# A change to a kernel

A Trainium2 kernel in raw Bass. Each change is traced through the code before it is run; then its result is given, and at the end why.

## The inputs

From the reference program:

~~~python
kernel_name = 'mk_seq_postln_d2_jaxref_r4_7ae0bc'
~~~

The reference program's inputs, by name, type and shape:

~~~text
L0_attn_x: float32 [2, 1024, 512]
L0_attn_cos: float32 [1024, 32]
L0_attn_sin: float32 [1024, 32]
L0_attn_Wq: float32 [512, 512]
L0_attn_Wk: float32 [512, 512]
L0_attn_Wv: float32 [512, 512]
L0_attn_Wo: float32 [512, 512]
L0_ffn_gate_up_packed: int32 [2816, 64]
L0_ffn_gate_up_scales: float16 [4, 2816]
L0_ffn_down_packed: int32 [512, 176]
L0_ffn_down_scales: float16 [11, 512]
L1_attn_Wq: float32 [32, 512]
L1_attn_Wk: float32 [32, 512]
L1_attn_Wog: float32 [512, 512]
L1_attn_Wig: float32 [512, 512]
L1_attn_Wo: float32 [512, 512]
L1_attn_g_norm_w: float32 [512]
L1_ffn_router_weight: float32 [512]
L1_ffn_router_bias: float32 [1]
L1_ffn_w1: float32 [512, 2048]
L1_ffn_b1: float32 [2048]
L1_ffn_w2: float32 [2048, 512]
L1_ffn_b2: float32 [512]
~~~

## The kernel

This version passes the check below. Parts that the changes do not touch are left out, as marked.

~~~python
from contextlib import ExitStack
import concourse.bass as bass
from concourse import mybir
F32 = mybir.dt.float32
F32R = mybir.dt.float32r
F16 = mybir.dt.float16
I32 = mybir.dt.int32
U16 = mybir.dt.uint16
ALU = mybir.AluOpType
ACT = mybir.ActivationFunctionType
AX = mybir.AxisListType
ds = bass.ds
P = 128
NB = 2
T = 1024
C = 512
KC = C // P
BLK = 512
TB = BLK // P
NBLK = NB * T // BLK
HEADS = 16
DH = C // HEADS
# ... lines 23 to 53 left out
class Constants:
    def __init__(self, nc, ctx):
        def sb(name, shape, dt=F32):
            return ctx.enter_context(nc.sbuf_tensor(name, shape, dt))
        self.ident = sb("ident", [P, P])
        self.ones = sb("ones", [P, P])
        self.before = sb("before", [P, P])
        self.head_mask = sb("head_mask", [P, P])
        self.upto = sb("upto", [P, P])
# ... lines 63 to 95 left out
class Carried:
    def __init__(self, nc, ctx):
        self.nc = nc
        size = 202 * 1024 + 64
        self.at = aligned(nc.sbuf_base)
        ctx.enter_context(nc.sbuf_tensor("arena", [P, size // 4], F32))
        self.ps = ctx.enter_context(nc.psum_tensor("ps", [P, 8, 512], F32))
        put = self.put
# ... lines 104 to 117 left out
    def put(self, name, shape, at, dt=F32):
        return self.nc.alloc_sbuf_tensor_at(name, shape, dt, offset=self.at + int(at * 1024))
def linear_attention(nc, x_in, xT, wT, gu_packed, gu_scales, dn_packed, dn_scales, dn_parts, carried, const):
    ctx, sems = ExitStack(), []
    ctx.callback(clear_semaphores, nc, sems)
    with ctx:
        def sb(name, shape, dt=F32):
            return ctx.enter_context(nc.sbuf_tensor(name, shape, dt))
        def sem(name):
            sems.append(nc.alloc_semaphore(name))
            return sems[-1]
        put = carried.put
# ... lines 130 to 170 left out
        ps = carried.ps
        KV, SMALL, PROJ, GROUP, ROWS_T = 0, 1, 4, 4, 0
# ... lines 173 to 188 left out
        s_xtl = sem("a_xt_lo_done")
# ... lines 190 to 227 left out
        s_qh = sem("a_q_hi_done")
        s_ql = sem("a_q_lo_done")
        s_y = sem("a_out_projected")
        s_r = sem("a_residual_added")
# ... lines 232 to 235 left out
        s_ft = sem("a_ffn_xt_transposed")
# ... lines 237 to 249 left out
        def _(sp):
# ... lines 251 to 267 left out
            def rows_of(n, tiles, s):
                first, last = TB * n + tiles[0], TB * n + tiles[-1] + 1
# ... lines 270 to 312 left out
        def _(act):
            def x_high(n):
# ... lines 315 to 317 left out
                cols = slice(2 * P, BLK) if n == 0 else slice(0, BLK)
# ... lines 319 to 433 left out
        def _(dve):
# ... lines 435 to 440 left out
            def x_low(n):
                dve.wait_ge(s_xth, n + 1)
                cols = slice(2 * P, BLK) if n == 0 else slice(0, BLK)
# ... lines 444 to 470 left out
            def kv_blocks(b):
                sums = ps[:, KV, 0:KC * (DH + 1)].rearrange("p (g e) -> p g e", g=KC)
                mask = const.head_mask[:, :].rearrange("p (h e) -> p h e", e=DH)
# ... lines 474 to 641 left out
        def _(pe):
# ... lines 643 to 646 left out
            def tile_kv(b, n, weights=(WK, WV)):
                i = NT * b + n
                h, t = n // TB, n % TB
                bank = PROJ + 2 * (n % 2)
# ... lines 651 to 805 left out
class FinishRows:
    def __init__(self, nc, x, y, junk, const, sb, sem):
        self.x, self.y, self.junk, self.const = x, y, junk, const
# ... lines 809 to 816 left out
        self.s_ye = sem("y_copied")
# ... lines 818 to 820 left out
        self.s_r = sem("fresidual_added")
# ... lines 822 to 848 left out
    def statistics(self, dve, b, t):
        dve.wait_ge(self.s_r, TB * b + t + 1)
# ... lines 851 to 854 left out
    def variance(self, dve, b):
# ... lines 856 to 860 left out
        dve.tensor_scalar(self.var[:, :], self.mv[:, :, 1], LN_EPS, None, ALU.add).then_inc(self.s_var, 1)
    def inverse_std(self, pool, b):
        pool.wait_ge(self.s_var, b + 1)
        pool.tensor_tensor(self.rstd[:, :], self.var[:, :], self.const.minus_half[:, :], ALU.pow).then_inc(self.s_rstd, 1)
# ... lines 865 to 871 left out
    def normalise(self, dve, b, t):
# ... lines 873 to 875 left out
        dve.tensor_scalar(x[:, t, :], x[:, t, :], self.mv[:, t, 0:1], self.rstd[:, t:t + 1], ALU.subtract,
                          ALU.mult).then_inc(self.s_out, 1)
HALF = 64
DK = 32
# ... lines 880 to 885 left out
def feed_forward_to_end(nc, carried, dn_packed, dn_parts, wqkT, wogT, wigT, woT, norm_w, router_w, router_b, x3, score,
# ... lines 887 to 889 left out
    with ctx:
        def sb(name, shape, dt=F32):
            return ctx.enter_context(nc.sbuf_tensor(name, shape, dt))
        def sem(name):
            sems.append(nc.alloc_semaphore(name))
            return sems[-1]
        WQK, WIG, WOG, WO = range(4)
        NW = 4
        REP = P // DK
        w_cols = [P, C, C, C]
        put = carried.put
# ... lines 901 to 906 left out
        acc = [[put(f"acc{part}_{i}", [P, BLK], 160 + 4 * part + 2 * i) for i in range(2)] for part in range(2)]
# ... lines 908 to 920 left out
        o_hi = put("o_hi", [P, KC, BLK], 132, F32R)
        o_lo = put("o_lo", [P, KC, BLK], 140, F32R)
        o_f = put("o_f", [P, KC, BLK], 160)
# ... lines 924 to 935 stand in the diff
        soft = put("soft", [P, TB, REP, DK], 194)
        decay = put("decay", [P, 4, TB, DK], 196)
        qx, qs, kx, ks = (put(name, [P, TB, DK], 198 + i / 2) for i, name in enumerate(("qx", "qs", "kx", "ks")))
        k_pair = put("k_pair", [P, TB, 2, DK], 200)
        q_pair = put("q_pair", [P, TB, 2, DK], 201)
# ... lines 941 to 972 left out
        scores = [put("scores0", [P, T], 152), put("scores1", [P, T], 104)]
# ... lines 974 to 985 left out
        row = [sb(f"row{b}", [P, NT8], I32) for b in range(NB)]
# ... lines 987 to 994 left out
        p_st = put("p_st", [P, 2, 6], 150 + 4 / 8)
        p_mv = [put(f"p_mv{i}", [P, 2, 2], 150 + (5 + i) / 8) for i in range(2)]
        p_var = [put(f"p_var{i}", [P, 2], 150 + (7 + i) / 8) for i in range(2)]
# ... lines 998 to 1004 stand in the diff
        LATE_Y = 1
        s_nw = sem("norm_w_loaded")
# ... lines 1007 to 1013 left out
        s_xtl = sem("bxt_lo_done")
# ... lines 1015 to 1026 left out
        s_sp = sem("softplus_done")
        s_sum = sem("gate_sums_done")
        s_dec = sem("decays_done")
# ... lines 1030 to 1043 stand in the diff
        s_ott = sem("o_transposed")
        s_oh = sem("o_hi_done")
        s_ol = sem("o_lo_done")
        s_of = sem("o_joined")
        s_go = sem("go_done")
        s_sg = sem("gsilu_done")
# ... lines 1050 to 1056 left out
        s_r = sem("gresidual_added")
# ... lines 1058 to 1129 left out
        rows = FinishRows(nc, x, y_sb, f_junk, const, sb, sem)
        block = ctx.enter_context(nc.Block())
        LAST = NBLK - 1
# ... lines 1133 to 1138 left out
            return NBLK if j == FRONT_X else None
        def unit(b, j, part):
            return 2 * (IT * b + j) + part
# ... lines 1142 to 1162 stand in the diff
        routed = score[:, TB:TB + NB * NT8]
        def raw(n):
            w = m_raw[n % SLOTS][:, :, :]
# ... lines 1166 to 1174 left out
        def _(sp):
# ... lines 1176 to 1189 left out
            sp.dma_start(w_raw[WQK][:, :, 0:2 * DK], wqkT).then_inc(s_w[WQK], 16)
            sp.dma_start(w_raw[WQK][:, :, 2 * DK:P], wqkT).then_inc(s_w[WQK], 16)
# ... lines 1192 to 1203 left out
            def chunk(n):
# ... lines 1205 to 1208 left out
                elif n == 2:
                    sp.wait_ge(s_su, TB * NBLK)
# ... lines 1211 to 1249 left out
        def _(act):
            def weight_high(i):
                act.wait_ge(s_w[i], 32 if i == WQK else 16)
                act.activation(w_hi[i][:, :, :], w_raw[i][:, :, :], ACT.Copy).then_inc(s_wh, 1)
            def x_high(k, c):
                act.wait_ge(s_tp, KC * (k - 1) + c + 1)
                act.activation(xt_hi[k % 2][:, c, :], ps[:, x_bank(k, c), :], ACT.Copy).then_inc(s_xth, 1)
# ... lines 1257 to 1262 left out
            def first_group(b, j, part):
# ... lines 1264 to 1269 left out
                act.activation(acc[part][u // 2 % 2][:, :], ps[:, FG, :], ACT.Copy, scale=gu_scale[:, part * IT + j, 0:1]).then_inc(s_g0, 1)
# ... lines 1271 to 1276 left out
            def f_high(k):
                act.wait_ge(s_h, k + 1)
                act.wait_ge(s_dn, max(0, k - HS + 1))
                act.activation(f_hi[k % HS][:, :], f_sg[k % 2][:, :], ACT.Copy).then_inc(s_hh, 1)
            def take_qk(n):
                act.wait_ge(s_qk, n + 1)
                act.wait_ge(s_sum, n)
                act.activation(qk_f[:, :], ps[:, qk_bank(n), :], ACT.Copy).then_inc(s_qkf, 1)
            def take_first_tokens():
                act.wait_ge(s_tok, 1)
                act.activation(first_tokens[:, :, :], ps[:, token_bank(0), :].rearrange("p (t f) -> p t f", t=TB)[:, :, 0:2 * DK],
                               ACT.Copy).then_inc(s_tkc, 1)
            def exponentials(n):
                act.wait_ge(s_qx, n + 1)
                act.activation(kx[:, :, :], tokens(n)[:, :, DK:2 * DK], ACT.Exp, scale=-1.0).then_inc(s_ke, 1)
                act.activation(qx[:, :, :], qx[:, :, :], ACT.Exp).then_inc(s_qe, 1)
            def softplus(n):
                act.wait_ge(s_ks, n + 1)
                act.activation(kx[:, :, :], ks[:, :, :], ACT.Exp).then_inc(s_k2, 1)
                act.wait_ge(s_k2, n + 1)
                act.wait_ge(s_tok, n + 1)
                act.activation(soft[:, :, :, :], kx[:, :, :].unsqueeze(2).to_broadcast([P, TB, REP, DK]), ACT.Ln, bias=1.0).then_inc(s_sp, 1)
            def decays(n):
                act.wait_ge(s_sum, n + 1)
                act.wait_ge(s_s, TB * n)
                act.activation(decay[:, :, :, :].rearrange("p a t d -> p (a t d)"), ps[:, qk_bank(n), :], ACT.Exp, scale=-1.0)
                act.activation(grow[:, :, :].rearrange("p t d -> p (t d)"), ps[:, qk_bank(n), 0:P], ACT.Exp)
                act.activation(dec[:, :], ps[:, token_bank(n), D_COL:D_COL + TB], ACT.Exp, scale=-1.0).then_inc(s_dec, 1)
            def take_pairs(n, t):
# ... lines 1306 to 1309 left out
                if i >= 2:
                    act.wait_ge(s_o, i - 1)
                act.activation(pair_t[t % 2][:, :, :].rearrange("d a n -> d (a n)"), ps[0:2 * DK, feature_bank(n, t), 0:2 * P], ACT.Copy).then_inc(s_pt, 1)
            def take_queries(n, t):
                i = TB * n + t
                act.wait_ge(s_ftt, i + 1)
                if n:
# ... lines 1317 to 1336 stand in the diff
                act.wait_ge(s_pl, KC * n)
                if i == 0:
                    act.wait_ge(rows.s_ss, TB * NBLK)
                if n >= 2:
                    act.wait_ge(s_rms, n - 1)
                act.activation(junk_a[:, :], o_tok[:, :], ACT.Square, accum_out=ss[n % 2][:, t:t + 1]).then_inc(s_ss, 1)
            def o_high(n, t):
# ... lines 1344 to 1347 left out
                act.activation(o_hi[:, :, t * P:(t + 1) * P], ps[:, OT, :].rearrange("p (m n) -> p m n", m=KC), ACT.Copy).then_inc(s_oh, 1)
            def silu(n, m):
# ... lines 1350 to 1354 left out
                elif m == 2:
                    act.wait_ge(s_o, TB * n + TB)
# ... lines 1357 to 1359 left out
                act.activation(sg[m][:, :], ps[:, gate_bank(n, m), :], ACT.Silu).then_inc(s_sg, 1)
            def fold_norm_w(chunks_of_c):
                act.wait_ge(s_nw, 16)
                act.wait_ge(s_w[WO], 16)
                for c in chunks_of_c:
                    act.activation(w_hi[WO][:, c, :], w_raw[WO][:, c, :], ACT.Copy, scale=nw[:, c:c + 1]).then_inc(s_fold, 1)
            def p_high(n, m):
                act.wait_ge(s_p, KC * n + m + 1)
                act.wait_ge(s_y, TB * n)
                act.activation(p_hi[:, m, :], sg[m][:, :], ACT.Copy).then_inc(s_ph, 1)
            def upper_half(n):
# ... lines 1371 to 1384 left out
                act.activation(m_hi[n][:, :, :], raw(n), ACT.Copy).then_inc(m_wh, 1)
# ... lines 1386 to 1389 left out
            def take_scores(b, bank):
                act.wait_ge(s_bc, b + 1)
                act.activation(scores[b][:, :].rearrange("p (a n) -> p a n", a=2), ps[:, bank:bank + 2, :], ACT.Copy).then_inc(s_sb, 1)
            def selected_high(b):
                for c in range(KC):
                    act.wait_ge(m_tp, KC * b + c + 1)
                    act.activation(mxt_hi[:, c, :], ps[:, H + c, :], ACT.Copy).then_inc(m_xth, 1)
            for b in range(NBLK):
                for j in range(IT):
# ... lines 1399 to 1420 left out
                    else:
                        act.activation(late_y[:, :], ps[:, LATE_Y, :], ACT.Copy).then_inc(s_ly, 1)
# ... lines 1423 to 1439 left out
            rows.take(act, LAST, 0, ps[:, FY, :], s_dn)
            for n in range(NBLK):
                for t in range(TB):
# ... lines 1443 to 1445 left out
                    if n == 0 and t == 0:
                        for u in range(1, TB):
                            rows.take(act, LAST, u, ps[:, FY + u, :], s_dn)
# ... lines 1449 to 1454 left out
                    elif n == 0 and t == 1:
                        rows.squares(act, LAST, range(2, TB))
                    elif n == 0 and t == 2:
# ... lines 1458 to 1464 stand in the diff
                        square_o(n, t - 1)
                    if n == 0 and t == 3:
                        take_qk(1)
# ... lines 1468 to 1487 left out
                silu(n, 1)
                if n < LAST:
                    decays(n + 1)
# ... lines 1491 to 1497 stand in the diff
                    take_pairs(n + 1, 0)
                p_high(n, 3)
            upper_half(2)
# ... lines 1501 to 1504 left out
            for b in range(NB):
                if b:
                    selected_high(b)
                for j in range(FT + 1):
                    if j < FT:
# ... lines 1510 to 1516 left out
                        act.activation(h_hi[j % HS][:, :], h[j % 2][:, :], ACT.Copy).then_inc(m_hh, 1)
                    if b == 0 and j == 2:
                        pair_weights(1)
                        take_scores(1, MY + 2)
# ... lines 1521 to 1526 left out
            for t in range(TB - 1):
# ... lines 1528 to 1530 left out
                act.activation(m_shift[:, t:t + 1], m_neg[:, t:t + 1], ACT.Copy, scale=m_rstd[:, t:t + 1]).then_inc(m_sf, 1)
# ... lines 1532 to 1535 left out
        def _(dve):
            def x_low(k, c):
                dve.wait_ge(s_xth, KC * (k - 1) + c + 1)
                dve.tensor_tensor(xt_lo[k % 2][:, c, :], ps[:, x_bank(k, c), :], xt_hi[k % 2][:, c, :].bitcast(F32), ALU.subtract).then_inc(s_xtl, 1)
# ... lines 1540 to 1545 left out
            def late_rows(u):
                r = x[LAST][:, TB - 1, :]
                if u == 12:
                    r = x[LAST][:, TB - 2, :]
                    dve.tensor_scalar(r, r, carried.last_mv[:, 0:1], carried.last_rstd[:, :], ALU.subtract, ALU.mult).then_inc(s_late, 1)
                elif u == 9:
                    dve.wait_ge(s_ly, 1)
                    dve.tensor_tensor(r, late_y[:, :], r, ALU.add).then_inc(s_late, 1)
# ... lines 1554 to 1556 left out
                elif u == 11:
# ... lines 1558 to 1561 left out
                    dve.tensor_scalar(carried.late_var[:, :], carried.late_mv[:, 1:2], LN_EPS, None, ALU.add).then_inc(s_late, 1)
                elif u == 15:
                    dve.wait_ge(s_lrstd, 1)
                    dve.tensor_scalar(r, r, carried.late_mv[:, 0:1], carried.late_rstd[:, :], ALU.subtract, ALU.mult).then_inc(s_late, 1)
# ... lines 1566 to 1570 left out
            def groups(b, j, part):
                u = unit(b, j, part)
                a = acc[part][u // 2 % 2]
                for c in range(1, KC):
# ... lines 1575 to 1579 left out
                    dve.scalar_tensor_tensor(out=a[:, :], in0=ps[:, FG + c, :], scalar=gu_scale[:, part * IT + j, c:c + 1],
                                             in1=a[:, :], op0=ALU.mult, op1=ALU.add).then_inc(s_acc, 1)
            def weight_low(i):
                dve.wait_ge(s_wh, i + 1)
                dve.tensor_tensor(w_lo[i][:, :, :], w_raw[i][:, :, :], w_hi[i][:, :, :].bitcast(F32), ALU.subtract).then_inc(s_wl, 1)
# ... lines 1585 to 1591 left out
            def q_shift(n):
# ... lines 1593 to 1596 left out
                dve.tensor_reduce(q_max[:, :], tokens(n)[:, :, 0:DK], AX.X, ALU.max).then_inc(s_qm, 1)
                dve.wait_ge(s_qm, n + 1)
                dve.tensor_tensor(qx[:, :, :], tokens(n)[:, :, 0:DK], q_max[:, :].unsqueeze(2).to_broadcast([P, TB, DK]),
                                  ALU.subtract).then_inc(s_qx, 1)
            def k_plus_one(n):
                dve.wait_ge(s_ke, n + 1)
                dve.tensor_scalar(kx[:, :, :], kx[:, :, :], 1.0, None, ALU.add).then_inc(s_k1, 1)
            def k_inverse(n):
                dve.wait_ge(s_k1, n + 1)
                dve.reciprocal(ks[:, :, :], kx[:, :, :]).then_inc(s_ks, 1)
# ... lines 1607 to 1609 left out
            def q_normalise(n):
                dve.wait_ge(s_qe, n + 1)
                dve.tensor_reduce(q_sum[:, :], qx[:, :, :], AX.X, ALU.add).then_inc(s_qn, 1)
# ... lines 1613 to 1615 left out
                dve.tensor_tensor(qs[:, :, :], qx[:, :, :], q_inv[:, :].unsqueeze(2).to_broadcast([P, TB, DK]), ALU.mult).then_inc(s_qn, 1)
# ... lines 1617 to 1620 left out
            def copies(v):
                return v.unsqueeze(2).to_broadcast([P, TB, REP, DK])
            def key_pairs(n):
                dve.wait_ge(s_dec, n + 1)
                dve.wait_ge(s_qn, 3 * n + 3)
                dve.wait_ge(s_su, TB * n)
                dve.tensor_tensor(k_pair[:, :, 0, :], ks[:, :, :], grow[:, :, :], ALU.mult)
                dve.tensor_tensor(k_pair[:, :, 1, :], ks[:, :, :], decay[:, 1, :, :], ALU.mult)
            def query_pairs(n):
                for a in range(2):
                    half = slice(a * HALF, (a + 1) * HALF)
                    dve.tensor_tensor(q_pair[half, :, a, :], qs[half, :, :], decay[half, 0, :, :], ALU.mult)
# ... lines 1633 to 1652 stand in the diff
                if i >= 2:
# ... lines 1654 to 1677 stand in the diff
                dve.tensor_tensor(o_lo[:, :, t * P:(t + 1) * P], ps[:, OT, :].rearrange("p (m n) -> p m n", m=KC),
                                  o_hi[:, :, t * P:(t + 1) * P].bitcast(F32), ALU.subtract).then_inc(s_ol, 1)
            def mean_square(n):
                dve.wait_ge(s_ss, TB * n + TB)
                dve.wait_ge(s_rms, n)
                dve.tensor_scalar(ms[:, :], ss[n % 2][:, :], 1.0 / C, GLA_EPS, ALU.mult, ALU.add).then_inc(s_ms, 1)
            def gated(n, m):
                k = KC * n + m
                dve.wait_ge(s_sg, k + 1)
                dve.wait_ge(s_of, TB * n + TB)
                dve.tensor_tensor(sg[m][:, :], sg[m][:, :], o_f[:, m, :], ALU.mult).then_inc(s_p, 1)
            def last_p_low(m):
                dve.wait_ge(s_ph, KC * LAST + m + 1)
                dve.tensor_tensor(p_lo[:, m, :], sg[m][:, :], p_hi[:, m, :].bitcast(F32), ALU.subtract).then_inc(s_pll, 1)
            def residual(n, t):
# ... lines 1693 to 1696 left out
                dve.scalar_tensor_tensor(out=x[n][:, t, :], in0=ps[:, y_bank(n, t), :], scalar=rms[n % 2][:, t:t + 1], in1=x[n][:, t, :],
                                         op0=ALU.mult, op1=ALU.add).then_inc(s_r, 1)
                dve.wait_ge(s_r, i + 1)
                dve.memset(filler[:, :], 0.0)
                dve.bn_stats(st[:, t, :], x[n][:, t, :]).then_inc(s_st, 1)
            def variance(n):
# ... lines 1703 to 1707 left out
                dve.tensor_scalar(var[:, :], mv[:, :, 1], LN_EPS, None, ALU.add).then_inc(s_var, 1)
            def normalise(n):
                dve.wait_ge(s_rstd, n + 1)
                for t in range(TB):
                    dve.tensor_scalar(x[n][:, t, :], x[n][:, t, :], mv[:, t, 0:1], rstd[:, t:t + 1], ALU.subtract,
                                      ALU.mult).then_inc(s_out, 1)
            def router(n):
                dve.wait_ge(s_out, TB * n + TB)
                dve.wait_ge(s_sc, n)
                if n == 0:
                    dve.wait_ge(s_rw, 32)
                    dve.wait_ge(rows.s_r, TB * NBLK)
                elif n == 2:
                    dve.wait_ge(s_cnt, 3 * NT8 - 1)
                for t in range(TB):
                    dve.wait_ge(s_dot, TB * n + t)
                    dve.tensor_tensor_reduce(out=router_junk[:, :], in0=x[n][:, t, :], in1=rw_sb[:, :], scale=1.0, scalar=0.0,
                                             op0=ALU.mult, op1=ALU.add, accum_out=dot[:, t:t + 1]).then_inc(s_dot, 1)
                dve.wait_ge(s_dot, TB * n + TB)
                dve.tensor_scalar(score[:, TB + TB * n:TB + TB * (n + 1)], dot[:, :], rb_sb[:, 0:1], None, ALU.add).then_inc(s_sc, 1)
            def lower_half(n):
                dve.wait_ge(m_wh, n + 1)
                dve.tensor_tensor(m_lo[n][:, :, :], raw(n), m_hi[n][:, :, :].bitcast(F32), ALU.subtract).then_inc(m_wl, 1)
            def diagonals(b):
# ... lines 1732 to 1738 left out
                dve.tensor_tensor(diag[b][:, :, :], const.ident[:, :].unsqueeze(1).to_broadcast([P, NT8, P]),
                                  routed[:, tiles].unsqueeze(2).to_broadcast([P, NT8, P]), ALU.mult).then_inc(s_diag, 1)
# ... lines 1741 to 1785 left out
            def selected_residual(b):
# ... lines 1787 to 1789 left out
                for t in range(TB):
                    dve.wait_ge(m_b2, 2 * TB * b + t + 1)
                    dve.scalar_tensor_tensor(out=xsel[b][:, t, :], in0=b2_sb[:, :], scalar=sel[b][:, t, 1:2], in1=xsel[b][:, t, :],
                                             op0=ALU.mult, op1=ALU.add).then_inc(m_b2, 1)
            def add_outputs(b):
                for t in range(TB):
                    dve.wait_ge(m_yt, TB * b + t + 1)
                    dve.wait_ge(m_b2, 2 * TB * b + TB + t + 1)
                    dve.scalar_tensor_tensor(out=xsel[b][:, t, :], in0=ps[:, MY + t, :], scalar=sel[b][:, t, 1:2], in1=xsel[b][:, t, :],
                                             op0=ALU.mult, op1=ALU.add).then_inc(m_r, 1)
# ... lines 1800 to 1802 left out
            def finish_selected(t):
# ... lines 1804 to 1806 left out
                dve.scalar_tensor_tensor(out=x_, in0=ps[:, MY + t, :], scalar=sel[1][:, t, 1:2], in1=x_, op0=ALU.mult, op1=ALU.add).then_inc(m_r, 1)
# ... lines 1808 to 1815 left out
                dve.tensor_scalar(m_var[:, t:t + 1], m_mv[:, t, 1:2], LN_EPS, None, ALU.add).then_inc(m_vr, 1)
                if t < TB - 1:
                    dve.tensor_scalar(m_neg[:, t:t + 1], m_mv[:, t, 0:1], -1.0, None, ALU.mult).then_inc(m_ng, 1)
            def normalise_selected(t):
                x_ = xsel[1][:, t, :]
                dve.wait_ge(m_rs, t + 2)
                dve.tensor_scalar(x_, x_, m_mv[:, t, 0:1], m_rstd[:, t:t + 1], ALU.subtract, ALU.mult).then_inc(m_out, 1)
            dve.memset(counts[:, 1, :], 0.0).then_inc(s_czero, 1)
            for b in range(NBLK):
                for j in range(IT):
# ... lines 1826 to 1847 left out
                    elif b < LAST:
                        if j == ROWS - 1:
                            rows.mean_square(dve, b - 1)
                        elif ROWS <= j < IT - 1:
                            rows.step(dve, b - 1, 2 * (j - ROWS) + 1)
                    elif j >= ROWS_LAST:
                        rows.step(dve, b - 1, 2 * (j - ROWS_LAST) + 1)
# ... lines 1855 to 1862 left out
                    elif b == LAST and j == FRONT_SUMS + 1:
                        key_copies(0)
                        rows.mean_square(dve, b - 1)
            weight_low(WIG)
            for c in range(KC):
# ... lines 1868 to 1879 stand in the diff
                    if n == 0 and t == 3:
                        weight_low(WOG)
                    if n == 1:
                        rows.add_residual(dve, LAST, t)
# ... lines 1884 to 1887 left out
                    if n == 0 and t == 1:
                        rows.mean_square(dve, LAST)
                    if n == LAST:
                        rank(0, 2 + t)
                if n == 1:
                    rows.variance(dve, LAST)
# ... lines 1894 to 1959 left out
            for b in range(NB):
                first, behind = ((0, PLAIN_0), (PLAIN_0, NPL))[b]
# ... lines 1962 to 1979 left out
        def _(pool):
# ... lines 1981 to 2109 left out
            for b in range(NB):
                for j in range(FT):
# ... lines 2112 to 2115 left out
                    pool.tensor_tensor(h_lo[j % HS][:, :], h[j % 2][:, :], h_hi[j % HS][:, :].bitcast(F32), ALU.subtract).then_inc(m_hl, 1)
# ... lines 2117 to 2125 left out
        def _(pe):
# ... lines 2127 to 2131 left out
            def project(b, j, part):
# ... lines 2133 to 2135 left out
                for c in range(KC):
                    if xn is not None:
                        pe.wait_ge(s_xtl, KC * (xn - 1) + c + 1)
# ... lines 2139 to 2147 left out
                    pe.matmul(ps[:, FG + c, :], gu_val[:, o, c, :], xt_hi[b % 2][:, c, :], start=True, stop=False)
                    pe.matmul(ps[:, FG + c, :], gu_val[:, o, c, :], xt_lo[b % 2][:, c, :], start=False, stop=True).then_inc(s_gu, 1)
            def down_tiles(k, tiles):
# ... lines 2151 to 2157 left out
                for t in tiles:
                    if k == 0 and t == LATE_Y:
                        pe.wait_ge(s_ly, 1)
                    if j == 0 and b:
                        pe.wait_ge(rows.s_ye, TB * (b - 1) + t + 1)
# ... lines 2163 to 2165 left out
                    ins.then_inc(s_dn, 1)
            def transpose_x(k, c):
                if k == NBLK + 1:
# ... lines 2169 to 2185 stand in the diff
                    bank_left(unit(LAST, FRONT_QK, 1), 0)
                for c in range(KC):
                    ins = three_products(pe, ps[:, qk_bank(n), :], w_hi[WQK][:, c, :], w_lo[WQK][:, c, :], xt_hi[n % 2][:, c, :], xt_lo[n % 2][:, c, :],
                                         c == 0, c == KC - 1)
# ... lines 2190 to 2196 stand in the diff
                    ins = pe.transpose(ps[:, token_bank(n), t * P:(t + 1) * P], qk_f[:, t * P:(t + 1) * P], const.ident[:, :])
                ins.then_inc(s_tok, 1)
            def gate_sums(n):
# ... lines 2200 to 2203 left out
                for a, m in enumerate((const.within, const.to_half, const.upto, const.before)):
                    pe.matmul(ps[:, qk_bank(n), a * P:(a + 1) * P], m[:, :], soft[:, :, 0, :], start=True, stop=True)
                for t in range(TB):
                    ins = pe.matmul(ps[:, token_bank(n), D_COL + t:D_COL + t + 1], soft[:, t, :, :].rearrange("p r d -> p (r d)"),
                                    const.ones[:, 0:1], start=True, stop=True)
                ins.then_inc(s_sum, 1)
            def transpose_features(n, t):
# ... lines 2211 to 2217 stand in the diff
                elif i == 1:
                    pe.wait_ge(rows.s_ye, TB * NBLK)
                F = feature_bank(n, t)
                pe.transpose(ps[0:2 * DK, F, 0:P], k_pair[:, t, :, :].rearrange("p a d -> p (a d)"), const.ident[:, :])
                pe.transpose(ps[0:2 * DK, F, P:2 * P], q_pair[:, t, :, :].rearrange("p a d -> p (a d)"), const.ident[:, :])
                pe.transpose(ps[:, F, 2 * P:3 * P], q_state[:, t, :, :].rearrange("p r d -> p (r d)"), const.ident[:, :]).then_inc(s_ftt, 1)
# ... lines 2224 to 2250 stand in the diff
                pe.wait_ge(s_ot, i + 1)
                pe.wait_ge(s_ol, i)
                for m in range(KC):
                    ins = pe.transpose(ps[:, OT, m * P:(m + 1) * P], o_tok[:, m * P:(m + 1) * P], const.ident[:, :])
                ins.then_inc(s_ott, 1)
            def gate_x(n, m, chunks_of_c=range(KC)):
                k = KC * n + m
                if n == 0:
                    if m == 0:
                        pe.wait_ge(s_wl, 2)
                    if m < 3:
# ... lines 2262 to 2275 stand in the diff
            def gate_o(n, m):
                if m == 0:
                    pe.wait_ge(s_ol, TB * n + TB)
# ... lines 2279 to 2295 left out
                if c == KC - 1:
                    ins.then_inc(s_y, 1)
            def out_bank_left(n, t):
# ... lines 2299 to 2307 stand in the diff
            def selected_transposes(b):
                pe.wait_ge(s_sel, 16 * TB * (b + 1))
                if b == 0:
                    pe.wait_ge(s_ol, TB * NBLK)
                    pe.wait_ge(s_ot, TB * NBLK)
                    pe.wait_ge(s_s, TB * NBLK)
                for c in range(KC):
                    if b:
                        pe.wait_ge(m_g, FT * b - KC + c + 1)
                    for t in range(TB):
                        ins = pe.transpose(ps[:, H + c, t * P:(t + 1) * P], xsel[b][:, t, c * P:(c + 1) * P], const.ident[:, :])
# ... lines 2319 to 2331 left out
            def down(b, j):
# ... lines 2333 to 2337 left out
                if b == 0 and j == 0:
                    pe.wait_ge(s_sb, NB)
                    pe.wait_ge(s_r, TB * NBLK)
# ... lines 2341 to 2356 left out
                if j == FT - 1:
                    ins.then_inc(m_yt, 1)
            def broadcast_scores(b, bank):
# ... lines 2360 to 2366 stand in the diff
                    ins = pe.matmul(ps[:, bank + a, :], const.ones[:, :], diag[b][:, 4 * a:4 * a + 4, :].rearrange("p a n -> p (a n)"),
                                    start=True, stop=True)
                ins.then_inc(s_bc, 1)
# ... lines 2370 to 2395 left out
            for c in range(KC):
                transpose_x(NBLK + 1, c)
            down_tiles(IT * NBLK - 1, range(TB))
# ... lines 2399 to 2408 stand in the diff
                        gate_x(0, t)
                    else:
                        project_qk(1)
# ... lines 2412 to 2430 left out
                if n < LAST:
                    gate_sums(n + 1)
                if n:
# ... lines 2434 to 2440 stand in the diff
            for t in range(2):
                out_bank_left(LAST, t)
                project_chunks(LAST, t, range(KC - 1))
# ... lines 2444 to 2450 left out
            broadcast_scores(1, MY + 2)
# ... lines 2452 to 2472 left out
def transformer_two_layers(nc, x, xT, wqT, wkT, wvT, woT, gu_packed, gu_scales, dn_packed, dn_scales,
# ... lines 2474 to 2481 left out
    with ExitStack() as ctx:
        const = Constants(nc, ctx)
        score = ctx.enter_context(nc.sbuf_tensor("score", [P, TB + NB * NT8], F32))
        carried = Carried(nc, ctx)
        linear_attention(nc, tiles(x), contracted(xT), [contracted(w) for w in (wkT, wvT, wqT, woT)],
                         gu_packed.rearrange("(k w) o -> w k o", w=P // NIB), gu_scales, dn_packed, dn_scales, dn_parts, carried, const)
# ... lines 2488 to 2528 left out
~~~

## The check

Each version is built for the chip and then run in the instruction-level simulator with its race detector on. The run must end, and the outputs must be finite and agree with the reference within bounds. A version can fail by a data race, a semaphore race, a deadlock, NaN or inf, wrong values, a read of memory that it has not written, or a refusal by the build. The simulator fills memory that was never written with NaN and refuses most reads of bytes that still belong to an earlier tile. The race detector takes semaphore waits and drains, with what follows from them, as order. Queue order serves between TensorE's matmuls and transposes, except in the row-tile case below; on another engine it does not order a compute instruction's write after an earlier compute instruction's read, whatever the distance. It also counts as data races, when nothing orders them, two engines on one PSUM bank and 32-partition quadrant, reads included; two matmuls from different row tiles of one tiling mode into one bank and quadrant; and two Pool instructions in which different Q7 cores both read or both write the same 16 partitions, the cores being counted from each operand's start partition. A wait on an engine's compute instruction covers its earlier compute instructions. Most reads of SBUF or PSUM bytes last written under another tensor's name are refused, padding included.

## Change 1, to the kernel above

~~~diff
--- before.py
+++ after.py
@@ -924,12 +924,11 @@
         p_hi = put("p_hi", [P, KC, BLK], 168, F32R)
         p_lo = put("p_lo", [P, KC, BLK], 176, F32R)
         q_state = put("q_state", [P, TB, REP, DK], 72)
-        k_end = put("k_end", [P, TB, REP, DK], 74)
+        k_end = put("k_end", [P, TB, DK], 74)
         pair_t = [put(f"pair_t{i}", [2 * DK, 2, P], 84 + i) for i in range(2)]
-        q_parts = [put(f"q_parts{i}", [P, P], 102 + i / 2, F32R) for i in range(2)]
+        q_rows = [put(f"q_rows{i}", [P, P], 102 + i / 2) for i in range(2)]
         at = [put(f"gat{i}", [P, P], 103 + i / 2) for i in range(2)]
-        state = [put(f"state{i}", [P, C], 104 + 2 * i) for i in range(2)]
-        s_parts = [put(f"s_parts{i}", [P, C], 148 + 2 * i, F32R) for i in range(2)]
+        state = [put(f"state{i}", [P, P], 104 + i / 2) for i in range(2)]
         o_tok = put("o_tok", [P, C], 184)
         qk_f = put("qk_f", [P, BLK], 194)
         first_tokens = put("first_tokens", [P, TB, 2 * DK], 192)
@@ -998,7 +997,7 @@
         p_rstd = [put(f"p_rstd{i}", [P, 2], 150 + (9 + i) / 8) for i in range(2)]
         m_filler = sb("mfiller", [P, 1])
         ps = carried.ps
-        G, Y, F, A, O, S, OT = 0, 2, 3, 4, 5, 6, 7
+        TOK, Y, F, AS, BC, OT = 3, 4, 5, 6, 6, 7
         D_COL = 128
         MY, H = 0, 4
         FY, FG = 0, 4
@@ -1030,14 +1029,11 @@
         s_ft = sem("features_ready")
         s_ftt = sem("features_transposed")
         s_pt = sem("pairs_taken")
-        s_qh = sem("q_parts_hi_done")
-        s_ql = sem("q_parts_lo_done")
+        s_qt = sem("queries_taken")
         s_a = sem("scores_done")
         s_at = sem("scores_masked")
         s_su = sem("state_update_done")
         s_s = sem("state_ready")
-        s_sh = sem("state_hi_done")
-        s_sl = sem("state_lo_done")
         s_o = sem("o_done")
         s_ot = sem("o_taken")
         s_ss = sem("o_squares_summed")
@@ -1142,21 +1138,21 @@
         def qk_bank(n):
             return F if n else FG
         def token_bank(n):
-            return A if n else FG + 1
+            return TOK if n else FG + 1
         def tokens(n):
             if n == 0:
                 return first_tokens[:, :, :]
             return ps[:, token_bank(n), :].rearrange("p (t f) -> p t f", t=TB)[:, :, 0:2 * DK]
         def gate_bank(n, m):
-            return {2: Y, 3: S}.get(m, G + m) if n == 0 else G + m % 2
+            return (0, 1, 2, AS)[m] if n == 0 else (Y, 0, Y, 1)[m]
+        def out_at(n, j):
+            return (3 + j % 2, slice((j // 2) * P, (j // 2 + 1) * P)) if n == 0 else (j, slice(0, P))
         def feature_bank(n, t):
             return OT if n == 0 and t == 0 else F
         def y_bank(n, t):
-            return (Y, F if n == LAST else G + 1)[t % 2]
+            return 2 + t % 2 if n == LAST else Y
         def x_bank(k, c):
-            if k <= NBLK + 1:
-                return FG + c
-            return G
+            return FG + c if k <= NBLK + 1 else F
         NPL = NB * NT8 // 2
         NPB = NPL // NB
         PLAIN_0 = 2
@@ -1317,20 +1313,18 @@
                     act.wait_ge(s_pl, KC * n - 1)
                 if i >= 2:
                     act.wait_ge(s_o, i - 1)
-                act.activation(q_parts[t % 2][:, :], ps[:, feature_bank(n, t), 2 * P:3 * P], ACT.Copy).then_inc(s_qh, 1)
-            def state_high(n, t):
-                i = TB * n + t
-                act.wait_ge(s_s, i + 1)
-                if i:
-                    act.wait_ge(s_o, i)
-                act.activation(s_parts[t % 2][:, :], state[t % 2][:, :], ACT.Copy).then_inc(s_sh, 1)
+                act.activation(q_rows[t % 2][:, :], ps[:, feature_bank(n, t), 2 * P:3 * P], ACT.Copy).then_inc(s_qt, 1)
             def take_o(n, t):
                 i = TB * n + t
                 act.wait_ge(s_o, i + 1)
                 act.wait_ge(s_ott, i)
                 act.wait_ge(s_ss, i)
                 act.wait_ge(s_pl, KC * n)
-                act.activation(o_tok[:, :], ps[:, O, :], ACT.Copy).then_inc(s_ot, 1)
+                if n == 0:
+                    chunks_out, chunks_in = "p (h a c) -> p a h c", ps[:, 3:5, 0:2 * P].rearrange("p a (h c) -> p a h c", c=P)
+                    act.activation(o_tok[:, :].rearrange(chunks_out, a=2, c=P), chunks_in, ACT.Copy).then_inc(s_ot, 1)
+                else:
+                    act.activation(o_tok[:, :].rearrange("p (j c) -> p j c", c=P), ps[:, 0:4, 0:P], ACT.Copy).then_inc(s_ot, 1)
             def square_o(n, t):
                 i = TB * n + t
                 act.wait_ge(s_ot, i + 1)
@@ -1458,7 +1452,6 @@
                         weight_high(WOG)
                     elif n == 0 and t == 3:
                         fold_norm_w(range(2))
-                    state_high(n, t)
                     if n == 0 and t == 0:
                         rows.squares(act, LAST, range(2))
                     if t:
@@ -1491,7 +1484,7 @@
                 p_high(n, 1)
                 silu(n, 2)
                 if n == 2:
-                    take_scores(0, O)
+                    take_scores(0, BC)
                 p_high(n, 2)
                 silu(n, 3)
                 if n < LAST:
@@ -1633,20 +1626,12 @@
             def query_copies(n):
                 dve.tensor_tensor(q_state[:, :, :, :], copies(qs[:, :, :]), copies(decay[:, 2, :, :]), ALU.mult)
             def key_copies(n):
-                dve.tensor_tensor(k_end[:, :, :, :], copies(ks[:, :, :]), copies(decay[:, 3, :, :]), ALU.mult).then_inc(s_ft, 1)
+                dve.tensor_tensor(k_end[:, :, :], ks[:, :, :], decay[:, 3, :, :], ALU.mult).then_inc(s_ft, 1)
             def features(n):
                 key_pairs(n)
                 query_pairs(n)
                 query_copies(n)
                 key_copies(n)
-            def q_low(n, t):
-                i = TB * n + t
-                dve.wait_ge(s_qh, i + 1)
-                q = q_parts[t % 2]
-                for a in (1, 3):
-                    part = slice(a * DK, (a + 1) * DK)
-                    ins = dve.tensor_tensor(q[part, :], ps[part, feature_bank(n, t), 2 * P:3 * P], q[part, :].bitcast(F32), ALU.subtract)
-                ins.then_inc(s_ql, 1)
             def mask(n, t):
                 i = TB * n + t
                 dve.wait_ge(s_a, i + 1)
@@ -1654,24 +1639,18 @@
                     dve.wait_ge(s_o, i - 1)
                 if n:
                     dve.wait_ge(s_pl, KC * n - 1)
-                dve.tensor_tensor(at[t % 2][:, :], ps[:, A, 0:P], const.upto[:, :], ALU.mult).then_inc(s_at, 1)
+                dve.tensor_tensor(at[t % 2][:, :], ps[:, AS, P:2 * P], const.upto[:, :], ALU.mult).then_inc(s_at, 1)
             def next_state(n, t):
                 i = TB * n + t
                 dve.wait_ge(s_su, i + 1)
-                if i >= 2:
-                    dve.wait_ge(s_sl, i - 1)
+                dve.wait_ge(s_a, i + 1)
+                dve.wait_ge(s_o, i)
                 if n % 2 == 0 and t == 0:
-                    dve.tensor_copy(state[t % 2][:, :], ps[:, S, :]).then_inc(s_s, 1)
+                    dve.tensor_copy(state[t % 2][:, :], ps[:, AS, 0:P]).then_inc(s_s, 1)
                 else:
                     dve.wait_ge(s_s, i)
                     dve.scalar_tensor_tensor(out=state[t % 2][:, :], in0=state[1 - t % 2][:, :], scalar=dec[:, t:t + 1],
-                                             in1=ps[:, S, :], op0=ALU.mult, op1=ALU.add).then_inc(s_s, 1)
-            def state_low(n, t):
-                i = TB * n + t
-                dve.wait_ge(s_sh, i + 1)
-                low = slice(P // 2, P)
-                dve.tensor_tensor(s_parts[t % 2][low, :], state[t % 2][low, :], s_parts[t % 2][low, :].bitcast(F32),
-                                  ALU.subtract).then_inc(s_sl, 1)
+                                             in1=ps[:, AS, 0:P], op0=ALU.mult, op1=ALU.add).then_inc(s_s, 1)
             def o_low(n, t):
                 i = TB * n + t
                 dve.wait_ge(s_oh, i + 1)
@@ -1868,12 +1847,10 @@
                 x_low(NBLK + 1, c)
             for n in range(NBLK):
                 for t in range(TB):
-                    q_low(n, t)
+                    mask(n, t)
                     next_state(n, t)
-                    mask(n, t)
                     if 0 < n < LAST:
                         x_low(NBLK + n + 1, t)
-                    state_low(n, t)
                     if n == 0 and t == 0:
                         for i in range(2 * (IT - ROWS_LAST), 3 * TB + 1):
                             rows.step(dve, LAST - 1, i)
@@ -2169,17 +2146,17 @@
                     bank_left(unit(NBLK, 0, 0), c)
                     pe.wait_ge(rows.s_out, TB * 2)
                 elif k > NBLK:
-                    if c:
-                        pe.wait_ge(s_xtl, KC * (k - 1) + c)
-                    else:
-                        pe.wait_ge(s_sg, KC * (k - NBLK - 1) - 1)
+                    i = TB * (k - NBLK - 1) + c
+                    pe.wait_ge(s_pt, i + 1)
+                    pe.wait_ge(s_qt, i + 1)
+                    if c == 0:
                         pe.wait_ge(rows.s_out, TB * (k - NBLK + 1))
                 for t in range(TB):
                     ins = pe.transpose(ps[:, x_bank(k, c), t * P:(t + 1) * P], x[k % NBLK][:, t, c * P:(c + 1) * P], const.ident[:, :])
                 ins.then_inc(s_tp, 1)
             def project_qk(n):
                 pe.wait_ge(s_xtl, KC * (NBLK + n))
-                pe.wait_ge(s_ql, TB * n)
+                pe.wait_ge(s_qt, TB * n)
                 pe.wait_ge(s_pt, TB * n)
                 if n == 0:
                     pe.wait_ge(s_wl, 1)
@@ -2190,7 +2167,7 @@
                 ins.then_inc(s_qk, 1)
             def transpose_qk(n):
                 pe.wait_ge(s_qkf, n + 1)
-                pe.wait_ge(s_at, TB * n)
+                pe.wait_ge(s_ot, TB * n)
                 if n == 0:
                     bank_left(unit(LAST, FRONT_TOK, 1), 1)
                 for t in range(TB):
@@ -2211,7 +2188,9 @@
                 i = TB * n + t
                 pe.wait_ge(s_ft, n + 1)
                 pe.wait_ge(s_pt, i)
-                pe.wait_ge(s_ql, i)
+                pe.wait_ge(s_qt, i)
+                if 0 < n < LAST:
+                    pe.wait_ge(s_xtl, KC * (NBLK + n) + t)
                 if i == 0:
                     pe.wait_ge(s_acc, 3 * unit(NBLK, 0, 0))
                     pe.wait_ge(s_xtl, KC * (NBLK + 1))
@@ -2224,27 +2203,42 @@
             def update(n, t):
                 i = TB * n + t
                 pe.wait_ge(s_s, i)
+                pe.wait_ge(s_at, i)
                 if n == 1 and t == 0:
                     pe.wait_ge(s_sg, KC)
                 if n == LAST and t == 0:
                     pe.wait_ge(s_sb, 1)
-                pe.matmul(ps[:, S, :], k_end[:, t, :, :].rearrange("p r d -> p (r d)"), x[n][:, t, :], start=True, stop=True).then_inc(s_su, 1)
+                for j in range(KC):
+                    ins = pe.matmul(ps[j * DK:(j + 1) * DK, AS, 0:P], k_end[:, t, :], x[n][:, t, j * P:(j + 1) * P],
+                                    start=True, stop=True, skip_group_check=True)
+                ins.then_inc(s_su, 1)
             def scores(n, t):
                 i = TB * n + t
                 pe.wait_ge(s_pt, i + 1)
                 pe.wait_ge(s_at, i)
                 pe.wait_ge(s_dec, n + 1)
-                pe.matmul(ps[:, A, 0:P], pair_t[t % 2][:, 0, :], pair_t[t % 2][:, 1, :], start=True, stop=True).then_inc(s_a, 1)
+                pe.matmul(ps[:, AS, P:2 * P], pair_t[t % 2][:, 0, :], pair_t[t % 2][:, 1, :], start=True, stop=True).then_inc(s_a, 1)
             def outputs(n, t):
                 i = TB * n + t
                 first = n % 2 == 0 and t == 0
                 pe.wait_ge(s_at, i + 1)
                 pe.wait_ge(s_ot, i)
-                ins = pe.matmul(ps[:, O, :], at[t % 2][:, :], x[n][:, t, :], start=True, stop=first)
                 if not first:
-                    pe.wait_ge(s_ql, i + 1)
-                    pe.wait_ge(s_sl, i)
-                    ins = pe.matmul(ps[:, O, :], q_parts[t % 2][:, :], s_parts[1 - t % 2][:, :], start=False, stop=True)
+                    pe.wait_ge(s_qt, i + 1)
+                    pe.wait_ge(s_s, i)
+                if i == 0:
+                    pe.wait_ge(rows.s_ye, TB * NBLK)
+                elif t == 0:
+                    pe.wait_ge(s_sg, KC * n)
+                for chunks_of_o in ((0, 1), (2, 3)) if n == 0 else (range(KC),):
+                    for j in chunks_of_o:
+                        bank, cols = out_at(n, j)
+                        ins = pe.matmul(ps[:, bank, cols], at[t % 2][:, :], x[n][:, t, j * P:(j + 1) * P], start=True, stop=first)
+                    if not first:
+                        for j in chunks_of_o:
+                            bank, cols = out_at(n, j)
+                            d = slice(j * DK, (j + 1) * DK)
+                            ins = pe.matmul(ps[:, bank, cols], q_rows[t % 2][d, :], state[1 - t % 2][d, :], start=False, stop=True)
                 ins.then_inc(s_o, 1)
             def transpose_o(n, t):
                 i = TB * n + t
@@ -2262,14 +2256,13 @@
                         pe.wait_ge(rows.s_ye, TB * LAST + m + 1)
                     else:
                         pe.wait_ge(s_s, TB)
-                elif m >= 2:
+                        pe.wait_ge(s_at, TB)
+                elif m == 0:
+                    pe.wait_ge(s_r, TB * n)
+                elif m == 2:
                     pe.wait_ge(s_sg, k - 1)
-                elif m == 1:
-                    pe.wait_ge(s_r, TB * n)
-                elif n < LAST:
-                    pe.wait_ge(s_xtl, KC * (NBLK + n + 1))
                 else:
-                    pe.wait_ge(s_sg, k - 1)
+                    pe.wait_ge(s_ot, TB * n + TB)
                 for c in chunks_of_c:
                     three_products(pe, ps[:, gate_bank(n, m), :], w_hi[WIG][:, c, m * P:(m + 1) * P], w_lo[WIG][:, c, m * P:(m + 1) * P],
                                    xt_hi[n % 2][:, c, :], xt_lo[n % 2][:, c, :], c == 0, False)
@@ -2299,9 +2292,11 @@
                 i = TB * n + t
                 if n == 0 and t == 0:
                     pe.wait_ge(s_wl, 4)
-                pe.wait_ge(s_r, max(i - 1, TB * n))
-                if t == 0:
-                    pe.wait_ge(s_ot, TB * n + TB)
+                pe.wait_ge(s_r, max(i - 1, TB * n) if n == LAST else i)
+                if t == 0 and n < LAST:
+                    pe.wait_ge(s_sg, KC * n + 3)
+                elif t == 0:
+                    pe.wait_ge(s_ot, TB * NBLK)
             def project_out(n, t):
                 out_bank_left(n, t)
                 project_chunks(n, t, range(KC))
@@ -2360,7 +2355,7 @@
                 pe.wait_ge(s_diag, b + 1)
                 if b == 0:
                     pe.wait_ge(s_ot, TB * LAST)
-                    pe.wait_ge(s_s, TB * LAST)
+                    pe.wait_ge(s_ol, TB * LAST)
                 else:
                     pe.wait_ge(s_r, TB * NBLK)
                 for a in range(2):
@@ -2399,10 +2394,10 @@
             for n in range(NBLK):
                 for t in range(TB):
                     transpose_features(n, t)
+                    update(n, t)
+                    scores(n, t)
                     if 0 < n < LAST:
                         transpose_x(NBLK + n + 1, t)
-                    update(n, t)
-                    scores(n, t)
                     if n:
                         project_out(n - 1, t)
                     elif t < 3:
@@ -2434,7 +2429,7 @@
                     gate_x(n, 2)
                 gate_o(n, 2)
                 if n == 2:
-                    broadcast_scores(0, O)
+                    broadcast_scores(0, BC)
                 if n:
                     gate_x(n, 3)
                 gate_o(n, 3)
~~~

### Trace

1. Hunks in order.
- `k_end` shrinks to [128,4,32]; `q_rows` F32 replaces `q_parts`; `state` becomes [128,128] at 104 and 104.5; `s_parts` goes.
- Banks: TOK 3, Y 4, F 5, AS 6, BC 6, OT 7 (before: G 0, Y 2, F 3, A 4, O 5, S 6). FY 0 and FG 4 stay.
- `s_qt` replaces `s_qh`/`s_ql`; `s_sh`, `s_sl` go.
- `token_bank` 3 for n>0; `gate_bank` (0,1,2,6) for n=0, (4,0,4,1) after; `out_at` banks 3,4 for n=0, 0..3 after; `y_bank` 4, or 2/3 for LAST; `x_bank` 5 for k>5.
- ACT: `take_queries` writes `q_rows`; `state_high` goes; `take_o` reads banks 3:5 or 0:4; `take_scores(0, BC)` reads banks 6,7.
- DVE: `q_low`, `state_low` go; `mask` reads bank 6 columns 128:256; `next_state` reads columns 0:128 with new waits; `mask` comes first.
- PE: new waits in `transpose_x`, `project_qk`, `transpose_qk`, `transpose_features`, `gate_x`, `out_bank_left`, `broadcast_scores`; `update` becomes four column-tiled matmuls; `outputs` gains four 32-row matmuls; `transpose_x` moves after `scores`.

2. Constants: NBLK = 2·1024/512 = 4, LAST = 3, TB = KC = 4, i = 4n+t. `state` ends at 105 KiB, inside its old range.

3. `update`. Each matmul has lhsT [128,32], rhs [128,128], output on partitions 0, 32, 64, 96 of bank 6. The Trainium skill, "TensorE: Matmul & The Clock Gate", allows tile positions at 0/32/64/96, taken from the start partitions; it also warns of a quadrant 3 fault in the XBUS table, and its col-tiling measurement of M=32 uses three tiles, though its 4×4 packing runs. Each `start=True` clears only its own quadrant, and no group accumulates. `scores` then writes columns 128:256 with `start=True`, which clears bits and leaves the data in 0:128. Values hold.

4. Bank 6, PE against DVE. `mask(i)` waits `s_a >= i+1`; `scores` follows `update` on PE, so both writes of trip i are complete. `update(i+1)` waits `s_s >= i+1` and `s_at >= i+1`, covering both DVE reads. `scores(i+1)` follows in PE order. For n=0, `gate_x(0,3)` waits `s_s >= 4` and `s_at >= 4`; `update(1,0)` waits `s_sg >= 4`. Closed by those lines.

5. `state` and `q_rows`. `next_state(i)` overwrites `state[t%2]`, last read by `outputs(i-1)` as `state[1 - t%2]`; `dve.wait_ge(s_o, i)` closes it. `outputs(i)` reads the state of trip i-1 after `s_s >= i`. At i=0 and i=8 `first` skips the read. `q_rows` reuse is behind `s_o >= i-1`.

6. `outputs`, n=0: do two row tiles share a bank? `out_at(0,j)`: j=0 bank 3 columns 0:128, j=1 bank 4 columns 0:128, j=2 bank 3 columns 128:256, j=3 bank 4 columns 128:256. For t=1 PE issues: full(j0, bank 3), full(j1, bank 4), row tile 0 into bank 3, row tile 32 into bank 4, full(j2, bank 3), full(j3, bank 4), row tile 64 into bank 3, row tile 96 into bank 4. The operands `q_rows[..][d, :]` and `state[..][d, :]` start at partition 32j with K=32, and each output covers 128 partitions, all four quadrants. So row tiles 0 and 64 both write bank 3, and row tiles 32 and 96 both write bank 4. No `wait_ge` stands inside `for chunks_of_o in ...`, and only the last matmul increments `s_o`. The Trainium skill, "PSUM — Partial Sum Buffer", states that different row tiles may not access one bank at the same time and that software must synchronise them. The check counts two matmuls from different row tiles of one tiling mode into one bank and quadrant as a race, and queue order does not serve across row tiles. What separates them is two full-array matmuls, a change of tiling mode. If order is chained from row tile 0 to the full matmul and on to row tile 64, the pair is ordered; the check names only waits and drains as carrying what follows. The Trainium skill does not say that a mode change drains the array. The suspicion stays open, first met at i=1.

7. Accumulation there: full(j2) with `start=True` clears bank 3's bits after j0's group has ended, and sets those of columns 128:256 before the row matmul adds. `take_o` maps chunk index h·2+a to bank 3+a, columns h·128, equal to `out_at`. For n>0 each j has its own bank.

8. Row tiles across trips, n=0. `outputs(i)` waits `s_ot >= i`, which follows `s_o >= i`; closed. From n=0 to n=1, bank 3 goes from row tiles 0/64 to 96 behind the same wait.

9. Bank 4 for n=0 is FG, also `qk_bank(0)` and `x_bank(5,0)`. `decays(0)` is covered by `scores` waiting `s_dec >= 1`; `x_low(5,·)` by `s_xtl >= KC*(NBLK+1)` at i=0. Bank 3 is FY+3, covered by `rows.s_ye >= 16`. `project_out(0,0)` into bank 4 waits `s_sg >= 3`; silu follows a gate matmul, but the order against `take_o(0,3)` rests on ACT lines left out.

10. Bank 3 as TOK. `transpose_qk(n)` waits `s_ot >= 4n`, so it follows the last `take_o` of block n-1. `outputs(n,0)` overwrites it after `s_dec >= n+1` (through `scores`) and `s_ft >= n+1`, which follows `s_qn` and `s_dec`. The token readers are covered. A cycle would need `transpose_qk(n)` issued before `outputs(n-1,3)`; the old wait `s_at >= 4n` allowed that position, and those lines (2412 to 2430) are left out.

11. Bank 5. `transpose_x(k,c)` waits `s_pt`, `s_qt >= i+1` with i = 4(k-5)+c; for n=1, k=6, i=4+c, matching. The next `transpose_features(1,t)` waits `s_xtl >= 20+t`; `x_low(6,c)` makes the count 20+c+1, so t=1 needs 21, from `x_low(6,0)`. Right. `project_qk(n)` waits `s_xtl >= 4(4+n)`. With `q_low` gone, ACT alone reads features.

12. DVE and PE order: `mask(i)`, `next_state(i)` needs `s_o >= i`, `outputs(i-1)` needs `s_at >= i` and `s_s >= i-1`, both earlier. `update(i)` needs `s_s >= i`, which needs `outputs(i-2)`. The position of `outputs` in the PE loop is left out; with a lag of at most one trip there is no cycle.

13. Bank 4 for n>0. `project_out(n-1,t)` waits `s_r >= i`; `gate_x(n,0)` waits `s_r >= 4n`; m=2 waits `s_sg >= k-1`, silu of m=0; m=1,3 wait `s_ot >= 4n+4` before banks 0, 1; `outputs` at t=0 waits `s_sg >= 4n`. Closed.

14. `broadcast_scores(0,6)` at n=2 writes banks 6,7 after `s_ot >= 12` and `s_ol >= 12`. The `s_s` wait goes, but `o_low(2,3)` follows `outputs(11)`; `next_state(11)` precedes it on DVE if `o_low` lags, in lines left out. `update(3,0)` waits `s_sb >= 1`; `transpose_o(3,0)` into bank 7 follows it in PE order.

15. Weighing. The waits in steps 4, 5, 8, 10, 11 and 13 close, apart from lines left out. The one printed fault is step 6: row tiles 0 and 64 write bank 3, and 32 and 96 write bank 4, with no semaphore between, on every schedule from i=1. It escapes only if the intervening full-array matmuls count as order. A build refusal of the partition-96 tiles is a lesser possibility. The forecast is a PSUM bank race.

Verdict before the run: it fails with a data race (chance of passing: 40 in 100).

### Result

The version failed with a data race.

~~~text
PsumBankConflict: PSUM bank conflict (core 0): PE WRITE(ps) and the earlier PE WRITE(ps) both use PSUM bank 3, partitions 0-31, and nothing orders them: the earlier instruction is PE instruction #2600 and engine PE is only synchronized with PE instructions through #2581. PSUM collision: two Tensor Engine matmuls from different row tiles (stationary operands at SBUF partitions 0 and 64, tiling mode 32x128) write the same PSUM bank quadrant (partitions 0-127 and 0-127) without ordering. The PE array runs different row tiles of one tiling mode concurrently; on trn2 this is NRT error 1004 (PSUM_COLLISION) at 4 or more fp32 columns per matmul and silently wrong sums at 1-2 columns.
Prior Instruction I-9218 :  PE Matmult out=[dt.float32@ps_set+1536:[[4096, 128], [1, 128]]] in=[dt.float32@state0_2944_set:[[128, 32], [1, 128]], dt.float32@q_rows1_2941_set:[[128, 32], [1, 128]]] start_tensor_calc=False stop_tensor_calc=True tile_size=(32, 128) tile_position=(0, 0) 
Current Instruction I-9222 :  PE Matmult out=[dt.float32@ps_set+1664:[[4096, 128], [1, 128]]] in=[dt.float32@state0_2944_set+8192:[[128, 32], [1, 128]], dt.float32@q_rows1_2941_set+8192:[[128, 32], [1, 128]]] start_tensor_calc=False stop_tensor_calc=True tile_size=(32, 128) tile_position=(64, 0) 
~~~

## Trying a fix

Step 6 found it: #2600, I-9222, is row tile 64 writing bank 3 at i=1, after I-9218, row tile 0, while PE is synchronized only through #2581. The full-array matmuls between supply no order for the check. A wait on the first pair's completion is needed; it also separates tiles 32 and 96.

~~~diff
--- before.py
+++ after.py
@@ -1031,4 +1031,5 @@
         s_pt = sem("pairs_taken")
         s_qt = sem("queries_taken")
+        s_opair = sem("first_o_pair_done")
         s_a = sem("scores_done")
         s_at = sem("scores_masked")
@@ -2240,4 +2241,7 @@
                             d = slice(j * DK, (j + 1) * DK)
                             ins = pe.matmul(ps[:, bank, cols], q_rows[t % 2][d, :], state[1 - t % 2][d, :], start=False, stop=True)
+                            if n == 0 and j == 1:
+                                ins.then_inc(s_opair, 1)
+                                pe.wait_ge(s_opair, t)
                 ins.then_inc(s_o, 1)
             def transpose_o(n, t):
~~~

At n=0 the first trip skips the row matmuls, so t=1, 2, 3 bring counts 1, 2, 3. The wait covers row tiles 0 and 32 before 64 and 96 are issued, and each later increment follows the previous wait. For n>0 the banks differ. One semaphore is added where the change freed three. The main risk is a hidden second fault: bank reuse or a cycle through the stricter s_ot waits, resting on left-out lines. Chance of passing: 77 in 100.

The patched version passed the check.

The run confirms that waiting on `s_opair` orders both row-tile pairs, 0/64 and 32/96; the patched version was not run on a chip. The cause says "#2600, I-9222, is row tile 64", but #2600 is the earlier instruction, I-9218, row tile 0. The patch cures the fault and keeps the change. For n=0 and t>0 the full matmuls for j=2 and 3 wait too, though only the row matmuls need to.

## Why change 1 failed

The deciding rule is in the check and in the Trainium skill, "PSUM — Partial Sum Buffer": different row tiles of one tiling mode may not write one bank and 32-partition quadrant at the same time, and software must order them. Before the change, `outputs` had only full-array matmuls into `ps[:, O, :]`, for which queue order serves. The skill reports error 1004 when such writes overlap at four or more fp32 columns; each of these writes 128.

The trace in hindsight. Step 6 decided it, with bank 3, row tiles 0 and 64, and trip i=1 as the likely first meeting.

In step 12, "`update(i)` needs `s_s >= i`, which needs `outputs(i-2)`" is right, but "with a lag of at most one trip there is no cycle" rested on left-out lines, as did parts of steps 9, 10 and 14, among them the place of `o_low(2,3)` after `next_state(11)`.

The first result settles that intervening full-array matmuls are not order for the check, and that the build accepts the partition-96 tiles. The patched version keeps the waits of steps 9, 10, 12 and 14 unchanged and passes, so they hold in the simulator.

To carry over. When a change splits a matmul into row tiles, list the PSUM bank and quadrants that each row tile writes. Where two row tiles of one tiling mode share a bank and quadrant, look for a semaphore wait or a drain that orders them, since neither disjoint columns nor full-array matmuls in between count as order for the check.
